# A change to a kernel

A Trainium2 kernel in raw Bass. Each change is traced through the code before it is run; then its result is given, and at the end why.

## The inputs

From the reference program:

~~~python
kernel_name = 'mk_seq_postln_d1_jaxref_r8_3904c6'
_drawn_inputs = setup_inputs
def setup_inputs(seed: int=0):
    np.random.seed(seed)
    _w = jnp.asarray
    def _L0_attn_setup():
        import jax, jax.numpy as jnp
        import numpy as np
        D_MODEL, N_HEADS, BATCH, SEQ = (128, 16, 2, 256)
        def get_freqs(seq, n_dim):
            inv_freq = 1.0 / 10000.0 ** (jnp.arange(0, n_dim, 2, dtype=jnp.float32) / n_dim)
            pos = jnp.arange(seq, dtype=jnp.float32)
            return pos[:, None] * inv_freq[None, :]
        def rope(x, freq):
            cos = jnp.cos(freq)[None, :, None, :]
            sin = jnp.sin(freq)[None, :, None, :]
            x1, x2 = (x[..., ::2], x[..., 1::2])
            r1 = x1 * cos - x2 * sin
            r2 = x1 * sin + x2 * cos
            return jnp.stack([r1, r2], axis=-1).reshape(x.shape)
        key = jax.random.key(seed)
        ks = jax.random.split(key, 5)
        w_scale = 0.01
        return {'x': jax.random.normal(ks[0], (BATCH, SEQ, D_MODEL), dtype=jnp.float32), 'qw': jax.random.normal(ks[1], (D_MODEL, D_MODEL), dtype=jnp.float32) * w_scale, 'kw': jax.random.normal(ks[2], (D_MODEL, D_MODEL), dtype=jnp.float32) * w_scale, 'vw': jax.random.normal(ks[3], (D_MODEL, D_MODEL), dtype=jnp.float32) * w_scale, 'ow': jax.random.normal(ks[4], (D_MODEL, D_MODEL), dtype=jnp.float32) * w_scale}
    _L0_attn_in = _L0_attn_setup()
    def _L0_ffn_setup():
        import jax, jax.numpy as jnp
        import numpy as np
        B, S, D, F, E, K = (4, 256, 128, 512, 4, 2)
        key = jax.random.key(seed)
        k = jax.random.split(key, 6)
        x = jax.random.normal(k[0], (B, S, D), jnp.float32)
        router_w = jax.random.normal(k[1], (D, E), jnp.float32) * D ** (-0.5)
        router_b = jnp.zeros((E,), jnp.float32)
        w1 = jax.random.normal(k[2], (E, D, F), jnp.float32) * 0.02
        w3 = jax.random.normal(k[3], (E, D, F), jnp.float32) * 0.02
        w2 = jax.random.normal(k[4], (E, F, D), jnp.float32) * 0.02
        return {'x': x, 'router_w': router_w, 'router_b': router_b, 'w1': w1, 'w3': w3, 'w2': w2}
    _L0_ffn_in = _L0_ffn_setup()
    _d = {'L0_attn_x': _L0_attn_in['x'], 'L0_attn_qw': _L0_attn_in['qw'], 'L0_attn_kw': _L0_attn_in['kw'], 'L0_attn_vw': _L0_attn_in['vw'], 'L0_attn_ow': _L0_attn_in['ow'], 'L0_ffn_router_w': _L0_ffn_in['router_w'], 'L0_ffn_router_b': _L0_ffn_in['router_b'], 'L0_ffn_w1': _L0_ffn_in['w1'], 'L0_ffn_w3': _L0_ffn_in['w3'], 'L0_ffn_w2': _L0_ffn_in['w2']}
    _x0 = _d['L0_attn_x']
    _d['L0_attn_x'] = jax.random.normal(jax.random.fold_in(jax.random.key(seed), 1), (2, 1024, 128), dtype=_x0.dtype)
    del _x0
    return _d
def setup_inputs(seed=0):
    import zlib
    import numpy as np
    out = dict(_drawn_inputs(seed))
    spreads = {'L0_ffn_router_b': (0.0, 0.8)}
    factors = {'L0_attn_qw': 8.0,
     'L0_attn_kw': 8.0,
     'L0_attn_vw': 8.0,
     'L0_attn_ow': 8.0,
     'L0_ffn_router_w': 8.0,
     'L0_ffn_w1': 6.408,
     'L0_ffn_w3': 6.392,
     'L0_ffn_w2': 6.372}
    for name, (base, spread) in spreads.items():
        noise = np.random.default_rng([zlib.crc32(name.encode()), seed]).standard_normal(out[name].shape)
        drawn = base * np.exp(spread * noise) if base else spread * noise
        out[name] = jnp.asarray(drawn.astype(out[name].dtype))
    for name, factor in factors.items():
        out[name] = (out[name] * factor).astype(out[name].dtype)
    return out
~~~

## The kernel

This version passes the check below. Parts that the changes do not touch are left out, as marked.

~~~python
from contextlib import ExitStack
import numpy as np
import concourse.bass as bass
from concourse import mybir
F32 = mybir.dt.float32
F32R = mybir.dt.float32r
BF16 = mybir.dt.bfloat16
ALU = mybir.AluOpType
ACT = mybir.ActivationFunctionType
AX = mybir.AxisListType
P = 128
B, S, D = 2, 1024, 128
H = 16
DH = D // H
E, F = 4, 512
T = B * S
EPS = 1e-5
GH = 4
QD = P // GH
NG = H // GH
GROUPS = B * NG
CH = 512
NC = S // CH
CHUNKS = T // CH
TI = CH // P
# ... lines 26 to 38 left out
FT = F // P
UNITS = E * FT
def s_width(j, half):
    return min(CH, QB * (j + 1) - half * CH)
S_UNITS = [(j // NB, prs, j, half) for j in range(S // QB) for half in range(j // NB + 1)
           for prs in (((0, 1),) if NPR * s_width(j, half) <= CH else ((0,), (1,)))]
# ... lines 45 to 48 left out
T_TILES = [(c, kt) for c in range(NC) for kt in range(TI * (c + 1))]
# ... lines 50 to 58 left out
HB = 4
# ... lines 60 to 74 left out
def stage_plan(with_s, with_t):
    s_units = S_UNITS if with_s else []
    t_units = [(u, 0) for u in T_UNITS[T_END[0]:]] if with_t else []
    def s_work(units):
        return sum(60 + len(prs) * s_width(j, half) for _, prs, j, half in units)
# ... lines 80 to 83 left out
    if not with_t:
        for unit in s_units:
            if done_s in PROJ_AT:
                plan.append(("P", PROJ_FIRST + 2 + PROJ_AT.index(done_s)))
            if done_s == V_AT:
                plan.append(("V", CHUNKS - 1))
            if done_s in T_AT:
                plan.append(("T", *T_UNITS[T_AT.index(done_s)], 1))
# ... lines 92 to 102 left out
    for x, ((c, kt, h), ahead) in enumerate(t_units):
        at = T_UNITS.index((c, kt, h)) + NT * ahead
        plan.append(("T", c, kt, h, ahead))
# ... lines 106 to 122 left out
    if not with_s:
# ... lines 124 to 126 left out
        plan += [("E", n) for n in range(E_LAST)] + [("NORM", NC - 1)]
# ... lines 128 to 132 left out
def steady_plan(order, done=0):
# ... lines 134 to 136 left out
    tiles, use, plan = iter(T_TILES[done + 1 if done else 0:]), iter(range(len(order))), []
    for letter in order:
        if letter == "s":
            plan.append(("S", *next(s_units)))
        if letter == "t":
            plan.append(("T", *next(t_units)))
        if letter == "p":
            c, kt = next(tiles)
# ... lines 145 to 154 left out
assert [sum(x[0] == k for x in STEADY) for k in ("S", "T", "PV", "MROWS", "NORM")] == [NS, NT, NPV, 2, 2]
# ... lines 156 to 159 left out
JOBS = [(s, step) for s, plan in enumerate(STAGES) for step in plan if step[0] in ("S", "MROWS", "NORM")]
JOB = {x: i for i, x in enumerate(JOBS)}
# ... lines 162 to 169 left out
PIECE = 3 * E * F // (GROUPS - 2)
# ... lines 171 to 174 left out
STAT_STEP = Y_STEP + UNITS - FT + 1
VAR_STEP = RSTD_STEP = STAT_STEP + 1
Z_STEP = VAR_STEP + 1
HEAD = Z_STEP + 1 - UNITS
assert C_STEPS <= UNITS and Y_STEP + UNITS > Z_STEP
def transformer_block(nc, x_tok, x_feat, qw, kw, vw, ow, router_w, router_b, w_all,
                      cos_t, sin_t, ident_d, mask_d, tri_d, out):
    nc.disable_value_cache = True
    ctx = ExitStack()
    with ctx:
        def sb(name, shape, dt=F32):
            return ctx.enter_context(nc.sbuf_tensor(name, shape, dt))
        def sem(name):
            return ctx.enter_context(nc.semaphore(name))
        def ps(name, *banks):
            return ctx.enter_context(nc.psum_tensor(name, [P, *banks, CH], F32))
        low = [ps(f"bank{i}") for i in range(2)]
        t_bank = [ps(f"t_bank{i}", 2) for i in range(TB)]
# ... lines 193 to 198 stand in the diff
        k_dram = nc.dram_tensor("k_scratch", (B * H * DH, PRODUCTS, S), BF16).ap()
        z_dram = nc.dram_tensor("zeros", (PARTS, S), BF16).ap()
        turns_sb = sb("turns_sb", [P, 2, S])
        cos_sb, sin_sb = turns_sb[:, 0, :], turns_sb[:, 1, :]
        ident, ident_b = sb("ident", [P, P]), sb("ident_b", [P, P], BF16)
        tri = sb("tri", [P, 2, E * E])
        wqk = sb("wqk", [P, 4, D])
        wv, wo = sb("wv", [P, D]), sb("wo", [P, D])
        rw, rb = sb("rw", [P, E]), sb("rb", [P, E])
        xT = sb("xT", [P, T])
        x_res = sb("x_res", [P, T // P, D])
        w_raw = sb("w_raw", [P, PIECE])
        w_hi, w_lo = sb("w_hi", [P, 3 * E * F], F32R), sb("w_lo", [P, 3 * E * F], F32R)
        by_sb = sb("by_sb", [P, 2, 2, CH])
# ... lines 213 to 220 left out
        early = num[:, 0:PB - 1, :, :].rearrange("p i h t -> p (i h t)").bitcast(BF16)\
            .rearrange("p (n r t) -> p n r t", n=2 * CHUNKS, r=PARTS)
        x_slots = x_res[:, :, :].rearrange("p i d -> p (i d)").rearrange("p (n t) -> p n t", t=CH)
# ... lines 224 to 239 left out
        v_tok = sb("v_tok", [P, T // P, D])
# ... lines 241 to 243 left out
        x1 = xT[:, :].rearrange("p (t d) -> p t d", d=D)
        x1_hi = [q_flat[0][:, ch * CH:(ch + 1) * CH] for ch in range(CHUNKS)]
        x1_lo = [k_flat[ch // 2][:, ch % 2 * CH:(ch % 2 + 1) * CH] for ch in range(CHUNKS)]
        stats, mv = sb("stats", [P, TI, 6]), sb("mv", [P, TI, 2])
        veps, rstd, minus_half = sb("veps", [P, TI]), sb("rstd", [P, TI]), sb("minus_half", [P, TI])
        logits = sb("logits", [P, TI, E])
        gt, ge = sb("gt", [P, TI, E, E]), sb("ge", [P, TI, E, E])
        rank, chosen = sb("rank", [P, TI, E]), sb("chosen", [P, TI, E])
        top, gate_w, second = sb("top", [P, TI]), sb("gate_w", [P, TI, E]), sb("second", [P, TI])
        gates = sb("gates", [P, T // P, E])
        hid_hi, hid_lo = q_flat[1][:, :].rearrange("p (n t) -> p n t", n=HB), sb("hid_lo", [P, HB, CH], F32R)
        hid, silu_sb, eo_sb = num[:, 0, :, :], num[:, 1, 0:2, :], num[:, 1, 2:4, :]
        y_sb, z_sb = (num[:, 2, i, :].rearrange("p (i d) -> p i d", i=TI) for i in range(2))
        ld_proj, ld_v, ld_res, ld_small = (sem(n) for n in ("ld_proj", "ld_v", "ld_res", "ld_small"))
        ld_tab = [sem(f"ld_tab{c}") for c in range(NC)]
        ld_x = [sem(f"ld_x{ch}") for ch in range(CHUNKS)]
        ld_w = sem("ld_w")
        zeros_stored = sem("zeros_stored")
        ops_filled = sem("ops_filled")
        q_loaded = [[sem(f"q_loaded{u}{c}") for c in range(NC)] for u in range(2)]
        k_loaded = [[sem(f"k_loaded{u}{c}") for c in range(NC)] for u in range(2)]
        v_laid = [sem(f"v_laid{u}") for u in range(2)]
# ... lines 266 to 271 stand in the diff
        job_ready, job_read = sem("job_ready"), sem("job_read")
        t_ready, t_exped = sem("t_ready"), sem("t_exped")
        masked, pv_done, o_copied = sem("masked"), sem("pv_done"), sem("o_copied")
        max_split, max_joined, split_step, ident_cast = sem("max_split"), sem("max_joined"), sem("split_step"), sem("ident_cast")
        rows_loaded = [sem(f"rows_loaded{c}") for c in range(NC)]
        dve_step = sem("dve_step")
        w_split, w_hi_done, causal_cleared = sem("w_split"), sem("w_hi_done"), sem("causal_cleared")
        c_mg, c_mgt, c_mgs, c_y, c_var, c_rstd, c_x1, c_x1t, c_hi, c_log, c_lo, c_tanh, c_store, c_top = (
            sem(n) for n in ("c_mg", "c_mgt", "c_mgs", "c_y", "c_var", "c_rstd", "c_x1", "c_x1t",
                             "c_hi", "c_log", "c_lo", "c_tanh", "c_store", "c_top"))
        c_done, c_x1s = sem("c_done"), sem("c_x1s")
        f_ab, f_silu, f_hid, f_hi, f_lo, f_eo, f_tr, f_y = (sem(n) for n in (
            "f_ab", "f_silu", "f_hid", "f_hi", "f_lo", "f_eo", "f_tr", "f_y"))
        f_w2 = sem("f_w2")
        c_step, f_step = sem("c_step"), sem("f_step")
        f_var, f_rstd, f_z = sem("f_var"), sem("f_rstd"), sem("f_z")
        out_stored = sem("out_stored")
        def load_table(eng, c):
            cols = slice(c * CH, (c + 1) * CH)
# ... lines 291 to 311 left out
        def _(sp):
            sp.sem_inc(out_stored, 16)
            for w, i in ((qw, 0), (kw, 2)):
                sp.dma_start(wqk[:, i, :], w).then_inc(ld_proj, 16)
            for ch in range(CHUNKS):
                sp.dma_start(xT[:, ch * CH:(ch + 1) * CH], x_feat[:, ch * CH:(ch + 1) * CH]).then_inc(ld_x[ch], 16)
                if ch == 1:
                    load_table(sp, 1)
                if ch == 0:
                    sp.dma_start(wv[:, :], vw).then_inc(ld_v, 16)
            sp.wait_ge(causal_cleared, 1)
            for dst, src in ((ident[:, :], ident_d), (causal[:, CH - QB:CH], mask_d)):
                sp.dma_start(dst, src).then_inc(ld_small, 16)
            sp.wait_ge(ops_filled, 1)
            sp.dma_start(z_dram, q_op[0][0:PARTS, 0, 0:NB, :, :].rearrange("p j i q -> p (j i q)"))\
                .then_inc(zeros_stored, 16)
            def store(n):
# ... lines 329 to 331 left out
                for part, (first, end, step) in enumerate((Q_AT, K_AT)[is_k]):
                    copies = len(range(first, end, step))
                    if n < PROJ_FIRST:
                        sp.wait_ge(part_ready[part], n + 1)
                    else:
                        sp.wait_ge(late_ready, n - PROJ_FIRST + 1)
                    sp.dma_start(dram[b * P:(b + 1) * P, first:end:step, c * CH:(c + 1) * CH],
# ... lines 339 to 342 left out
            sp.wait_ge(parts_stored[0], 2 * PARTS * 16)
            load_q(sp, 0, 0, 0, range(GH))
            for n in range(2, 2 * NC):
                store(n)
            sp.wait_ge(parts_stored[1], 2 * PARTS * 16)
            load_q(sp, 0, 0, 1, range(GH))
            load_k(sp, 0, 0, 1)
            sp.wait_ge(ops_filled, 4)
            for c in range(NC):
                load_q(sp, 1, 1, c, range(GH))
                load_k(sp, 1, 1, c)
            def send_rows(s, step, to):
                c = step[1]
                sp.wait_ge(job_read, SB + JOB[s, step] + 1)
                for h in range(GH):
                    sp.dma_start(
# ... lines 359 to 362 left out
            sp.wait_ge(zeros_stored, 16)
            for dst, src in ((wo[:, :], ow), (rw[:, :], router_w),
                             (tri[:, :, :], tri_d), (rb[:, :], router_b.partition_broadcast(P))):
                sp.dma_start(dst, src).then_inc(ld_small, 16)
            def stage(plan, s, u, load=False):
                n = s - 1
                v = 1 - u
                for step in plan:
                    if step[0] == "MROWS":
                        send_rows(s, step, u if step[1] == 0 else v)
                    if not load:
                        continue
                    if step == ("T", 1, 0, 0, 0):
                        sp.wait_ge(t_ready, NT * n + SEG_T[0])
# ... lines 377 to 383 stand in the diff
                            store(PROJ_FIRST + 1)
                    if step == ("T", 1, TI, 0, 0):
                        sp.wait_ge(t_ready, NT * n + T_END[2 * TI - 1])
                        load_k(sp, s + 1, v, 0)
                        sp.wait_ge(w_split, 1 + n)
                        sp.dma_start(w_raw[:, :], w_all[:, bass.ds(n * PIECE, PIECE)]).then_inc(ld_w, 16)
                    if step == ("END",):
                        sp.wait_ge(t_ready, NT * n + NT)
                        load_q(sp, s + 1, v, 1, range(GH))
                        load_k(sp, s + 1, v, 1)
# ... lines 394 to 406 stand in the diff
                pool.sem_inc(credit, 1)
            pool.memset(q_flat[0][:, :].bitcast(F32), 0.0).then_inc(ops_filled, 1)
            pool.memset(k_op[0][:, :, :], 1.0).then_inc(ops_filled, 1)
            def third_part(n):
                pool.wait_ge(part_ready[1], n + 1)
                pool.tensor_tensor(rope_part(n, 2), roped[:, n % 2, :], rope_part(n, 1),
                                   ALU.subtract).then_inc(part_ready[2], 1)
            def late_block(k):
                n, r = PROJ_FIRST + k // LATE_STEPS, k % LATE_STEPS
                at = n - PROJ_FIRST
                cols = slice(n // 2 % NC * CH, (n // 2 % NC + 1) * CH)
                by_cos, by_sin = late_turn[at]
                if r == 0:
                    pool.wait_ge(late_turned, at + 1)
                    ins = pool.tensor_tensor(by_cos, by_cos, cos_sb[:, cols], ALU.mult)
                if r == 1:
                    ins = pool.tensor_tensor(by_sin, by_sin, sin_sb[:, cols], ALU.mult)
# ... lines 424 to 431 left out
                if r == 4:
                    ins = pool.tensor_tensor(by_cos, by_cos, rope_part(n, 0), ALU.subtract)
                if r == 6:
                    ins = pool.tensor_tensor(rope_part(n, 2), by_cos, rope_part(n, 1), ALU.subtract)
# ... lines 436 to 449 left out
            def lay_v(g, b, u):
                pool.tensor_copy(v_op[u][:, :, :, 0:DH],
                                 v_tok[:, bass.ds(b * KT, KT), bass.ds(g * GH * DH, GH * DH)]
                                 .rearrange("p k (h d) -> p k h d", h=GH)).then_inc(v_laid[u], 1)
            def split_max(s, c):
# ... lines 455 to 464 left out
                then(pool.tensor_scalar(neg_max[:, :, :], top, -1.0, None, ALU.mult), 1)
                then(pool.tensor_copy(part[:, :, 0, :], neg_max[:, :, :]), 2)
                then(pool.tensor_tensor(rest[:, :, :], neg_max[:, :, :], part[:, :, 0, :], ALU.subtract), 3)
                then(pool.tensor_copy(part[:, :, 1, :], rest[:, :, :]), 4)
                then(pool.tensor_tensor(part[:, :, 2, :], rest[:, :, :], part[:, :, 1, :], ALU.subtract), 5)
                pool.sem_inc(max_split, 1)
            def stage(plan, n, u, split=False):
                done = 0
                for step in plan:
# ... lines 474 to 479 left out
                    if 0 <= n < GROUPS - 1 and step == ("T", 1, 1, 0, 0):
                        pool.wait_ge(pv_done, PB + NPV * n)
                        lay_v((n + 1) % NG, (n + 1) // NG, u)
                    if step[0] == "C":
                        between(0, step[1], first=True)
                    if step[0] == "E":
                        experts(0, step[1])
                    if step[0] != "T":
# ... lines 488 to 497 left out
                    if split and step == ("T", 1, 0, 1, 0):
                        pool.wait_ge(w_hi_done, n)
                        pool.tensor_tensor(w_lo[:, bass.ds((n - 1) * PIECE, PIECE)], w_raw[:, :],
                                           w_hi[:, bass.ds((n - 1) * PIECE, PIECE)].bitcast(F32), ALU.subtract)\
# ... lines 502 to 504 left out
                if n > 2:
                    third_part(n - 1)
            third_part(PROJ_FIRST - 1)
            pool.wait_ge(v_cleared, 4)
            pool.wait_ge(v_copied, NC)
            lay_v(0, 0, 0)
            stage(PROLOGUE, -1, 0)
            for n in range(GROUPS - 1):
                stage(STAGES[n + 1], n, 1 - n % 2, split=n > 0)
            def between(ch, r, first=False):
                if first and r == 9:
                    pool.wait_ge(c_x1, 1 + ch + 1)
                    pool.tensor_copy(x1[:, ch * TI:(ch + 1) * TI, :].rearrange("p i d -> p (i d)"), x1_w[:, :])\
                        .then_inc(c_store, 1)
                if r == 3:
# ... lines 520 to 526 stand in the diff
                    pool.tensor_tensor(hid_lo[:, m % HB, :], hid[:, m % HB, :], hid_hi[:, m % HB, :].bitcast(F32),
                                       ALU.subtract).then_inc(f_lo, 1)
# ... lines 529 to 534 stand in the diff
                experts(0, n)
            for i in range(0, CHUNKS - 1):
                for n in range(HEAD, HEAD + UNITS):
                    if n >= UNITS:
                        experts(i + 1, n - UNITS)
                    experts(i, n)
                    between(i + 1, n - HEAD)
            for n in range(HEAD, Z_STEP + 1):
                experts(CHUNKS - 1, n)
        @block.scalar
        def _(act):
            for credit in (c_hi, c_mgs, c_store, o_copied):
                act.sem_inc(credit, 1)
            load_table(act, 0)
            act.wait_ge(ld_proj, 32)
            for i in (0, 2):
                pair = wqk[:, i, :].rearrange("p (n two) -> p n two", two=2)
                turn = wqk[:, i + 1, :].rearrange("p (n two) -> p n two", two=2)
                act.activation(turn[:, :, 0], pair[:, :, 1], ACT.Copy, scale=-1.0)
                act.activation(turn[:, :, 1], pair[:, :, 0], ACT.Copy).then_inc(rot_ready, 1)
            def copy_v(ch):
                act.wait_ge(v_proj, ch + 1)
                act.activation(v_tok[:, ch * TI:(ch + 1) * TI, :].rearrange("p k d -> p (k d)"),
                               bank[2][:, :], ACT.Copy).then_inc(v_copied, 1)
            def second_part(n):
                act.wait_ge(rest_ready, n + 1)
                act.activation(rope_part(n, 1), roped[:, n % 2, :], ACT.Copy).then_inc(part_ready[1], 1)
            def first_part(n):
                act.wait_ge(roped_ready, n + 1)
                act.activation(rope_part(n, 0), roped[:, n % 2, :], ACT.Copy).then_inc(part_ready[0], 1)
            def copy_turns(n):
                act.wait_ge(proj_ready, n + 1)
                pair, at = 3 + 2 * (n % 2), n - PROJ_FIRST
                act.activation(late_turn[at][0], bank[pair][:, :], ACT.Copy)
                act.activation(late_turn[at][1], bank[pair + 1][:, :], ACT.Copy).then_inc(late_turned, 1)
# ... lines 570 to 582 left out
            act.activation(ident_b[:, :], ident[:, :], ACT.Copy).then_inc(ident_cast, 1)
# ... lines 584 to 593 left out
            def stage(plan, n, split=False):
                scale = float(DH) ** -0.5
                for step in plan:
                    if split and step == ("T", 1, 0, 0, 0):
                        act.wait_ge(ld_w, n * 16)
                        act.activation(w_hi[:, bass.ds((n - 1) * PIECE, PIECE)], w_raw[:, :], ACT.Copy)\
                            .then_inc(w_hi_done, 1)
                    if step[0] == "T":
# ... lines 602 to 613 left out
                    if step[0] == "OCOPY":
# ... lines 615 to 617 left out
                        act.activation(o_sb[c][:, :], o_bank[:, :], ACT.Copy).then_inc(o_copied, 1)
                    if step[0] == "C" and step[1] == 12:
                        between(0, 0, 0, step[1])
                    if step[0] == "E":
# ... lines 622 to 625 left out
            def between(ch, b, c, r):
                turns = bank[7]
                if r == 0:
                    act.wait_ge(job_read, SB + NJOBS)
                    act.wait_ge(c_mgt, 1 + ch)
                    act.activation(mg_w[:, :].rearrange("p (i g r) -> p i g r", i=TI, g=NG),
                                   merged[:, bass.ds(b * NG + 1, NG), bass.ds(c * TI, TI), :]
                                   .rearrange("p g i r -> p i g r"), ACT.Copy).then_inc(c_mg, 1)
                if r == 1:
                    act.wait_ge(c_mgt, 1 + ch + 1)
                    act.wait_ge(c_y, 1 + ch)
                    act.activation(mg_t[:, :], turns[:, :], ACT.Copy).then_inc(c_mgs, 1)
                if r == 7:
                    act.wait_ge(c_x1t, 1 + ch + 1)
                    act.activation(x1_hi[ch], turns[:, :], ACT.Copy).then_inc(c_hi, 1)
                if r == 8:
                    act.wait_ge(c_log, 1 + ch)
                    act.wait_ge(c_lo, 1 + ch + 1)
                    act.activation(x1_tw[:, :], turns[:, :], ACT.Copy).then_inc(c_x1s, 1)
                if r == 9:
                    act.wait_ge(c_x1, 1 + ch + 1)
                    act.activation(x1[:, bass.ds(ch * TI, TI), :].rearrange("p i d -> p (i d)"), x1_w[:, :], ACT.Copy)\
# ... lines 648 to 650 left out
                    act.wait_ge(c_done, ch * 2 + 1)
                    act.activation(gate_w[:, :, :], logits[:, :, :], ACT.Tanh).then_inc(c_tanh, 1)
            def experts_hi(ch, n):
                if 1 <= n <= UNITS:
                    m = n - 1
                    act.wait_ge(f_hid, ch * UNITS + m + 1 + 2)
                    act.wait_ge(f_w2, ch * UNITS + m + 1)
                    act.activation(hid_hi[:, m % HB, :], hid[:, m % HB, :], ACT.Copy).then_inc(f_hi, 1)
            def experts_silu(ch, n):
                if n < UNITS:
                    act.wait_ge(f_ab, ch * UNITS + n + 1)
                    act.wait_ge(f_hid, ch * UNITS + n + 1)
                    act.activation(silu_sb[:, n % 2, :], bank[2 * (n % 2)][:, :], ACT.Silu).then_inc(f_silu, 1)
                if n >= EO_STEP and (n - EO_STEP) % FT == 0 and n < EO_STEP + UNITS:
# ... lines 665 to 671 stand in the diff
                experts_hi(0, n)
                experts_silu(0, n)
            for i in range(0, CHUNKS - 1):
                for n in range(HEAD, HEAD + UNITS):
                    if n == HEAD + 1:
                        between(i + 1, (i + 1) // NC, (i + 1) % NC, 1)
                    experts_hi(i, n)
                    if n >= UNITS:
                        experts_hi(i + 1, n - UNITS)
                    if n != HEAD + 1:
                        between(i + 1, (i + 1) // NC, (i + 1) % NC, n - HEAD)
                    experts_silu(i, n)
                    if n >= UNITS:
                        experts_silu(i + 1, n - UNITS)
# ... lines 686 to 691 stand in the diff
                dve.sem_inc(credit, 1)
            steps = [0]
            def step_done(ins, looped=None):
                steps[0] += 1
                ins.then_inc(dve_step, 1)
                dve.wait_ge(dve_step, steps[0])
            dve.sem_inc(job_read, SB)
            dve.sem_inc(f_hid, 2)
            dve.sem_inc(f_lo, HB)
            dve.memset(causal[:, 0:CH - QB], 0.0).then_inc(causal_cleared, 1)
            for u in range(2):
                dve.memset(v_op[u][:, :, :, :], 0.0).then_inc(v_cleared, 1)
            dve.wait_ge(v_cleared, 2)
            for u in range(2):
                dve.memset(v_op[u][:, :, :, DH:DH + 1], 1.0).then_inc(v_cleared, 1)
            def first_rest(n):
                dve.wait_ge(part_ready[0], n + 1)
                dve.tensor_tensor(roped[:, n % 2, :], roped[:, n % 2, :], rope_part(n, 0), ALU.subtract)\
                    .then_inc(rest_ready, 1)
            def turns_of(n):
                c = n // 2 % NC
                cols = slice(c * CH, (c + 1) * CH)
# ... lines 714 to 719 left out
                dve.tensor_tensor(by_cos[:, n % 2, :], bank[pair][:, :], cos_sb[:, cols], ALU.mult)
                dve.tensor_tensor(by_sin[:, n % 2, :], bank[pair + 1][:, :], sin_sb[:, cols], ALU.mult)\
# ... lines 722 to 726 left out
            def third_part(n):
                dve.wait_ge(part_ready[1], n + 1)
                dve.tensor_tensor(rope_part(n, 2), roped[:, n % 2, :], rope_part(n, 1), ALU.subtract)\
# ... lines 730 to 743 left out
            def stage(plan, s, chain):
                seen, done = set(), 0
                for step in plan:
                    if step[0] == "S":
                        _, c, prs, j, half = step
                        width = s_width(j, half)
# ... lines 750 to 754 left out
                        for i, pr in enumerate(prs):
                            at = slice(i * width, (i + 1) * width)
                            if half == c:
                                if j == 0 and i == 0 and plan is PROLOGUE:
                                    dve.wait_ge(ld_small, 16 * 2)
                                ins = dve.tensor_tensor_reduce(
                                    masked_s[job % SB][:, at], ring(s, step)[:, at], causal[:, CH - width:CH],
                                    1.0, LOWEST, ALU.add, ALU.max, maxima[:, half, pr, j:j + 1])
                            else:
                                ins = dve.tensor_reduce(maxima[:, half, pr, j:j + 1], ring(s, step)[:, at],
# ... lines 765 to 775 left out
                    if step[0] == "NORM":
# ... lines 777 to 783 left out
                        dve.tensor_tensor(
                            merged[:, bass.ds(slot, 1), c * TI:(c + 1) * TI, :]
                            .rearrange("p g i (h d) -> p (g i) h d", h=GH),
                            view[:, :, :, 0:DH], rden[:, c, :, :].unsqueeze(3).broadcast_to([P, TI, GH, DH]),
                            ALU.mult).then_inc(job_read, 1)
                    if step[0] == "C":
                        between(0, step[1], first=True)
                    if step[0] == "E":
                        experts(0, step[1])
            CHAIN_0, CHAIN = 0, NC
            base = steps[0]
            stage(PROLOGUE, 0, base)
            for s in range(1, GROUPS):
                stage(STAGES[s], s, base + CHAIN_0 + (s - 1) * CHAIN)
            last_base = base + CHAIN_0 + (GROUPS - 1) * CHAIN
            def statistics(src, step_sem):
                for i in range(TI):
                    dve.bn_stats(stats[:, i, :], src(i)).then_inc(step_sem, 1)
            def variance(step_sem, chain, var_sem):
                for i in range(TI):
                    dve.wait_ge(step_sem, chain + (i + 1))
# ... lines 805 to 812 stand in the diff
                C_CHAIN = 1 + 2 * TI + 12
                turns = bank[0] if first else bank[7]
                def then(ins, k):
                    ins.then_inc(c_step, 1)
                    dve.wait_ge(c_step, ch * C_CHAIN + k)
                k = 1 + 2 * TI
                if first and r == 0:
                    dve.wait_ge(job_read, SB + LAST_JOBS)
                    dve.wait_ge(c_mgt, 1 + ch)
                    dve.tensor_copy(mg_w[:, :].rearrange("p (i g r) -> p i g r", i=TI, g=NG),
                                    merged[:, 1:1 + NG, 0:TI, :].rearrange("p g i r -> p i g r")).then_inc(c_mg, 1)
                if first and r == 1:
                    dve.wait_ge(c_mgt, 1 + ch + 1)
                    dve.wait_ge(c_y, 1 + ch)
                    dve.tensor_copy(mg_t[:, :], turns[:, :]).then_inc(c_mgs, 1)
                if r == 1:
                    dve.wait_ge(c_y, 1 + ch + 1)
                    then(dve.tensor_tensor(resid[:, :], turns[:, :],
                                           x_res[:, bass.ds(ch * TI, TI), :].rearrange("p i d -> p (i d)"), ALU.add), 1)
                if r == 2:
                    statistics(lambda i: resid[:, i * D:(i + 1) * D], c_step)
                if r == 3:
                    variance(c_step, ch * C_CHAIN + 1, c_var)
                if r == 5:
# ... lines 837 to 839 left out
                    normalise(lambda i: resid[:, i * D:(i + 1) * D], lambda i: x1_w[:, i * D:(i + 1) * D], c_x1)
# ... lines 841 to 843 left out
                if r == 7:
                    dve.wait_ge(c_hi, 1 + ch + 1)
                    dve.tensor_tensor(x1_lo[ch], turns[:, :],
                                      x1_hi[ch].bitcast(F32), ALU.subtract).then_inc(c_lo, 1)
                a = logits[:, :, :].unsqueeze(2).broadcast_to([P, TI, E, E])
                z = logits[:, :, :].unsqueeze(3).broadcast_to([P, TI, E, E])
                upper = tri[:, 0:1, :].broadcast_to([P, TI, E * E])
                lower = tri[:, 1:2, :].broadcast_to([P, TI, E * E])
# ... lines 852 to 856 left out
                if r == 9:
                    dve.wait_ge(c_log, 1 + ch + 1)
                    then(dve.tensor_tensor(logits[:, :, :], turns[:, 0:TI * E].rearrange("p (i e) -> p i e", i=TI),
                                           rb[:, :].unsqueeze(1).broadcast_to([P, TI, E]), ALU.add), k + 1)
                    then(dve.tensor_tensor(gt[:, :, :, :], a, z, ALU.is_gt), k + 2)
                    then(dve.tensor_tensor(ge[:, :, :, :], a, z, ALU.is_ge), k + 3)
                    then(dve.tensor_tensor(gt_f, gt_f, upper, ALU.mult), k + 4)
                if r == 10:
                    then(dve.tensor_tensor(ge_f, ge_f, lower, ALU.mult), k + 5)
# ... lines 866 to 868 left out
                if r == 11:
                    then(dve.tensor_scalar(chosen[:, :, :], rank[:, :, :], 1.5, None, ALU.is_lt), k + 9)
                    then(dve.tensor_tensor(logits[:, :, :], logits[:, :, :],
                                           top[:, :].unsqueeze(2).broadcast_to([P, TI, E]), ALU.subtract), k + 10)
                    then(dve.tensor_tensor(gate_w[:, :, :], logits[:, :, :], chosen[:, :, :], ALU.mult), k + 11)
                    then(dve.tensor_reduce(second[:, :], gate_w[:, :, :], AX.X, ALU.add), k + 12)
                    dve.scalar_tensor_tensor(logits[:, :, :], second[:, :].unsqueeze(2).broadcast_to([P, TI, E]), -0.5,
                                             logits[:, :, :], ALU.mult, ALU.add).then_inc(c_top, 1)
                if r == C_STEPS - 1:
                    dve.wait_ge(c_tanh, ch + 1)
                    dve.tensor_scalar(gate_w[:, :, :], gate_w[:, :, :], 0.5, 0.5, ALU.mult, ALU.add)\
                        .then_inc(c_done, 1)
                    dve.wait_ge(c_done, 1 + 2 * ch + 1)
                    dve.tensor_tensor(gates[:, bass.ds(ch * TI, TI), :], gate_w[:, :, :], chosen[:, :, :],
                                      ALU.mult).then_inc(c_done, 1)
                    dve.wait_ge(c_done, 1 + 2 * ch + 2)
            def experts(ch, n):
                if n < UNITS:
                    dve.wait_ge(f_silu, ch * UNITS + n + 1)
# ... lines 888 to 901 stand in the diff
                            y_sb[:, i, :], bank[6][:, i * D:(i + 1) * D],
                            gates[:, bass.ds(ch * TI + i, 1), e:e + 1].rearrange("p i e -> p (i e)"),
                            before, ALU.mult, ALU.add)
                    ins.then_inc(f_y, 1)
                if n == STAT_STEP:
                    dve.wait_ge(f_y, 1 + ch * E + E)
                    statistics(lambda i: y_sb[:, i, :], f_step)
                if n == VAR_STEP:
                    variance(f_step, ch * (2 * TI), f_var)
# ... lines 911 to 917 stand in the diff
            for n in range(E_LAST, HEAD):
                experts(0, n)
            for i in range(0, CHUNKS - 1):
                for n in range(HEAD, HEAD + UNITS):
                    if n >= UNITS:
                        experts(i + 1, n - UNITS)
                    experts(i, n)
                    between(i + 1, n - HEAD)
            for n in range(HEAD, Z_STEP + 1):
                experts(CHUNKS - 1, n)
        @block.tensor
        def _(pe):
            for credit in (c_mgt, c_y, c_log, c_x1t):
                pe.sem_inc(credit, 1)
            pe.wait_ge(rot_ready, 2)
            def project(n):
# ... lines 934 to 940 left out
                for turn in range(2):
                    ins = pe.matmul(bank[3 + 2 * (n % 2) + turn][:, :], wqk[:, 2 * is_k + turn, :],
                                    xT[:, ch * CH:(ch + 1) * CH], start=True, stop=True)
                ins.then_inc(proj_ready, 1)
            def project_v(ch):
# ... lines 946 to 950 left out
                for i in range(TI):
                    ins = pe.matmul(bank[2][:, i * D:(i + 1) * D],
# ... lines 953 to 964 left out
            def stage(plan, s, u, turn_u):
# ... lines 966 to 972 left out
                for step in plan:
                    if step[0] == "S":
                        _, c, prs, j, half = step
                        once(q_loaded[u][c], (2 * turn_u - 1) * (16 * GH), ("q", c))
                        once(k_loaded[u][half], turn_u * (16 * GH), ("k", half))
                        lo, width = half * CH, s_width(j, half)
                        pe.wait_ge(job_read, JOB[s, step] + 1)
                        for i, pr in enumerate(prs):
# ... lines 981 to 988 left out
                    if plan is PROLOGUE and step == ("T", 0, 0, 0, 1):
                        pe.wait_ge(v_copied, CHUNKS)
                        pe.wait_ge(late_turned, 2 * CHUNKS - PROJ_FIRST)
                    if step[0] == "T":
# ... lines 993 to 1000 left out
                        for pr in range(h, h + each):
                            for i in range(2):
                                rows = slice(i * HR, (i + 1) * HR)
# ... lines 1004 to 1033 left out
                    if step[0] == "NORM":
# ... lines 1035 to 1038 left out
                        for i in range(TI):
                            ins = pe.transpose(ring(s, step)[:, i * P:(i + 1) * P], o_sb[c][:, i * P:(i + 1) * P],
                                               ident[:, :])
# ... lines 1042 to 1044 left out
                    if step[0] == "E":
                        if step[1] == 0:
                            pe.wait_ge(c_top, 2)
                            pe.sem_inc(f_w2, HB)
                            pe.sem_inc(f_tr, 2)
# ... lines 1050 to 1054 left out
            def between(ch, r, first=False):
                turns = bank[0] if first else bank[7]
                if r == 0:
                    pe.wait_ge(c_mg, ch + 1)
                    pe.wait_ge(c_top, 1 + ch)
                    for i in range(TI):
                        ins = pe.transpose(turns[:, i * P:(i + 1) * P], mg_w[:, i * P:(i + 1) * P], ident[:, :])
                    ins.then_inc(c_mgt, 1)
                if r == 1:
                    pe.wait_ge(c_mgs, 1 + ch + 1)
                    for i in range(TI):
                        ins = pe.matmul(turns[:, i * D:(i + 1) * D], mg_t[:, i * P:(i + 1) * P], wo[:, :],
                                        start=True, stop=True)
                    ins.then_inc(c_y, 1)
                if r == 6:
                    pe.wait_ge(c_x1, 1 + ch + 1)
                    for i in range(TI):
                        ins = pe.transpose(turns[:, i * P:(i + 1) * P], x1_w[:, i * P:(i + 1) * P], ident[:, :])
                    ins.then_inc(c_x1t, 1)
                if r == 8:
                    pe.wait_ge(c_x1s, ch + 1)
                    for i in range(TI):
                        ins = pe.matmul(turns[:, i * E:(i + 1) * E], x1_tw[:, i * P:(i + 1) * P], rw[:, :],
                                        start=True, stop=True)
                    ins.then_inc(c_log, 1)
            def experts(ch, n):
                if n < UNITS:
                    if n == 0:
                        pe.wait_ge(c_lo, 1 + ch + 1)
                    pe.wait_ge(f_hid, ch * UNITS + n + 1)
                    for w in range(2):
                        at = slice(w * E * F + n * P, w * E * F + (n + 1) * P)
                        for k, (ws, xs) in enumerate(((w_hi, x1_hi), (w_hi, x1_lo), (w_lo, x1_hi))):
                            ins = pe.matmul(bank[2 * (n % 2) + w][:, :], ws[:, at], xs[ch],
                                            start=k == 0, stop=k == 2)
                    ins.then_inc(f_ab, 1)
                if W2_LAG <= n < UNITS + W2_LAG:
                    m = n - W2_LAG
                    e, f = divmod(m, FT)
                    if f == 0:
                        pe.wait_ge(f_eo, ch * E + e + 1)
                    pe.wait_ge(f_hi, ch * UNITS + m + 1)
                    at = slice(2 * E * F + m * P, 2 * E * F + (m + 1) * P)
                    for k, (ws, hs) in enumerate(((w_hi, hid_hi), (w_lo, hid_hi), (w_hi, hid_lo))):
                        if k == 2:
                            pe.wait_ge(f_lo, ch * UNITS + m + 1 + HB)
                        ins = pe.matmul(bank[4 + e % 2][:, :], ws[:, at], hs[:, m % HB, :],
                                        start=f == 0 and k == 0, stop=f == FT - 1 and k == 2)
# ... lines 1103 to 1114 stand in the diff
            stage(LAST, GROUPS, 0, 0)
            for n in range(E_LAST, HEAD):
                experts(0, n)
            pe.wait_ge(job_read, SB + NJOBS)
            for i in range(0, CHUNKS - 1):
                for n in range(HEAD, HEAD + UNITS):
                    if n >= UNITS:
                        experts(i + 1, n - UNITS)
                    experts(i, n)
                    between(i + 1, n - HEAD)
            for n in range(HEAD, Z_STEP + 1):
                experts(CHUNKS - 1, n)
def kernel(**inputs):
    import concourse.bacc as bacc
    from concourse.bass_utils import run_bass_kernel_spmd
    x = np.ascontiguousarray(inputs["L0_attn_x"])
    tokens = x.reshape(T, D)
    w1 = inputs["L0_ffn_w1"].transpose(1, 0, 2).reshape(D, E * F)
    w3 = inputs["L0_ffn_w3"].transpose(1, 0, 2).reshape(D, E * F)
    w2 = inputs["L0_ffn_w2"].reshape(E * FT, P, D).transpose(1, 0, 2).reshape(P, E * F)
    inv_freq = np.float32(1.0) / np.float32(10000.0) ** (np.arange(0, DH, 2, dtype=np.float32) / np.float32(DH))
    freq = (np.arange(S, dtype=np.float32)[:, None] * inv_freq[None, :]).astype(np.float32)
    row = (np.arange(D) % DH) // 2
    arrays = {
        "x_tok": tokens, "x_feat": np.ascontiguousarray(tokens.T),
# ... lines 1140 to 1142 left out
        "cos_t": np.cos(freq).T[row], "sin_t": np.sin(freq).T[row],
        "ident": np.eye(P, dtype=np.float32),
        "mask": np.where(np.arange(QB)[None, :] > (np.arange(P) % QB)[:, None], np.float32(MASKED), np.float32(0)),
        "tri": np.broadcast_to(np.stack([np.triu(np.ones((E, E), np.float32), 1).ravel(),
                                         np.tril(np.ones((E, E), np.float32), -1).ravel()]), (P, 2, E * E)),
# ... lines 1148 to 1152 left out
    out = nc.dram_tensor("out_tokens", (T, D), F32, kind="ExternalOutput").ap()
    transformer_block(nc, *args, out)
    r = run_bass_kernel_spmd(nc, [{f"in_{n}": a for n, a in arrays.items()}], core_ids=[0])
    return r.results[0]["out_tokens"].reshape(B, S, D)
~~~

## The check

Each version is built for the chip and then run in the instruction-level simulator with its race detector on. The run must end, and the outputs must be finite and agree with the reference within bounds. A version can fail by a data race, a semaphore race, a deadlock, NaN or inf, wrong values, a read of memory that it has not written, or a refusal by the build. The simulator fills memory that was never written with NaN and refuses most reads of bytes that still belong to an earlier tile. The race detector takes semaphore waits and drains, with what follows from them, as order. Queue order serves between TensorE's matmuls and transposes, except in the row-tile case below; on another engine it does not order a compute instruction's write after an earlier compute instruction's read, whatever the distance. It also counts as data races, when nothing orders them, two engines on one PSUM bank and 32-partition quadrant, reads included; two matmuls from different row tiles of one tiling mode into one bank and quadrant; and two Pool instructions in which different Q7 cores both read or both write the same 16 partitions, the cores being counted from each operand's start partition. A wait on an engine's compute instruction covers its earlier compute instructions. Most reads of SBUF or PSUM bytes last written under another tensor's name are refused, padding included.

## Change 1, to the kernel above

~~~diff
--- before.py
+++ after.py
@@ -193,6 +193,9 @@
         o_bank, small_bank = ps("o_bank"), ps("small_bank")
         bank = [*low, *(t[:, i, :] for t in t_bank for i in range(2)), o_bank, small_bank]
         job_bank = [low[0], low[1], small_bank]
+        def halves(ch, e):
+            parts = 2 if (ch, e) == (CHUNKS - 1, E - 1) else 1
+            return [slice(k * CH // parts, (k + 1) * CH // parts) for k in range(parts)]
         def ring(s, step):
             return small_bank if s == GROUPS else job_bank[JOB[s, step] % SB]
         q_dram = nc.dram_tensor("q_scratch", (B * H * DH, PRODUCTS, S), BF16).ap()
@@ -266,6 +269,7 @@
         rot_ready, proj_ready, turned, roped_ready, rest_ready = (sem(n) for n in (
             "rot_ready", "proj_ready", "turned", "roped_ready", "rest_ready"))
         part_ready = [sem(f"part_ready{r}") for r in range(PARTS)]
+        last_z = sem("last_z")
         late_turned, late_step, late_ready = sem("late_turned"), sem("late_step"), sem("late_ready")
         parts_stored = [sem(f"parts_stored{i}") for i in range(CHUNKS)]
         v_proj, v_cleared, v_copied = (sem(n) for n in ("v_proj", "v_cleared", "v_copied"))
@@ -377,7 +381,6 @@
                         if s + 1 == NG:
                             for ch in range(NC, CHUNKS):
                                 sp.wait_ge(parts_stored[ch], 2 * PARTS * 16)
-                            sp.dma_start(x_res[:, :, :], x_tok.rearrange("(t p) d -> p t d", p=P)).then_inc(ld_res, 16)
                         load_q(sp, s + 1, v, 0, range(GH))
                         if s == 2:
                             store(PROJ_FIRST)
@@ -394,13 +397,16 @@
                         if s == 2:
                             store(PROJ_FIRST + 2)
                             store(PROJ_FIRST + 3)
+                        if s + 1 == NG:
+                            sp.dma_start(x_res[:, :, :], x_tok.rearrange("(t p) d -> p t d", p=P)).then_inc(ld_res, 16)
             for s in range(1, GROUPS + 1):
                 stage(STAGES[s], s, s % 2, load=s < GROUPS - 1)
             for ch in range(0, CHUNKS):
+                tiles = TI // 2 if ch == CHUNKS - 1 else TI
                 sp.wait_ge(f_z, 1 + ch + 1)
-                sp.dma_start(out[bass.ds(ch * CH, CH), :].rearrange("(t p) d -> p t d", p=P), z_sb[:, :, :])\
+                sp.dma_start(out[ch * CH:ch * CH + tiles * P, :].rearrange("(t p) d -> p t d", p=P), z_sb[:, 0:tiles, :])\
                     .then_inc(out_stored, 16)
-            sp.wait_ge(out_stored, 16 * CHUNKS + 16)
+            sp.wait_ge(out_stored, 16 * (CHUNKS + 1) + 16)
         @block.gpsimd
         def _(pool):
             for credit in (w_split,):
@@ -520,7 +526,7 @@
                     pool.wait_ge(c_var, ch + 1)
                     pool.tensor_tensor(rstd[:, :], veps[:, :], minus_half[:, :], ALU.pow).then_inc(c_rstd, 1)
             def experts(ch, n):
-                if 1 <= n <= UNITS:
+                if 1 <= n <= UNITS and not (ch == CHUNKS - 1 and n == UNITS):
                     m = n - 1
                     pool.wait_ge(f_hi, ch * UNITS + m + 1)
                     pool.wait_ge(f_w2, ch * UNITS + m + 1)
@@ -529,6 +535,13 @@
                 if n == RSTD_STEP:
                     pool.wait_ge(f_var, ch + 1)
                     pool.tensor_tensor(rstd[:, :], veps[:, :], minus_half[:, :], ALU.pow).then_inc(f_rstd, 1)
+                if ch == CHUNKS - 1 and n == Z_STEP:
+                    pool.wait_ge(out_stored, ch * 16 + 16)
+                    pool.wait_ge(f_rstd, ch + 1)
+                    for i in range(TI // 2, TI):
+                        ins = pool.tensor_scalar(z_sb[:, i, :], y_sb[:, i, :], mv[:, i, 0:1], rstd[:, i:i + 1],
+                                                 ALU.subtract, ALU.mult)
+                    ins.then_inc(last_z, 1)
             pool.wait_ge(ops_filled, 6)
             stage(LAST, GROUPS - 1, 0)
             for n in range(E_LAST, HEAD):
@@ -665,7 +678,8 @@
                     e = (n - EO_STEP) // FT
                     act.wait_ge(f_w2, ch * UNITS + (FT * (e + 1) + HB))
                     act.wait_ge(f_tr, ch * E + e + 1)
-                    act.activation(eo_sb[:, e % 2, :], bank[4 + e % 2][:, :], ACT.Copy).then_inc(f_eo, 1)
+                    for half in halves(ch, e):
+                        act.activation(eo_sb[:, e % 2, half], bank[4 + e % 2][:, half], ACT.Copy).then_inc(f_eo, 1)
             act.sem_inc(f_eo, 2)
             stage(LAST, GROUPS - 1)
             for n in range(E_LAST, HEAD):
@@ -686,6 +700,9 @@
             for n in range(HEAD, Z_STEP + 1):
                 experts_hi(CHUNKS - 1, n)
                 experts_silu(CHUNKS - 1, n)
+            act.wait_ge(last_z, 1)
+            act.dma_start(out[T - CH // 2:T, :].rearrange("(t p) d -> p t d", p=P), z_sb[:, TI // 2:TI, :])\
+                .then_inc(out_stored, 16)
         @block.vector
         def _(dve):
             for credit in (c_lo, c_done, c_x1, c_top, f_y, f_z):
@@ -805,8 +822,8 @@
                     dve.bn_aggr(mv[:, i, :], stats[:, i, :]).then_inc(step_sem, 1)
                 dve.wait_ge(step_sem, chain + 2 * TI)
                 dve.tensor_scalar(veps[:, :], mv[:, :, 1], EPS, None, ALU.add).then_inc(var_sem, 1)
-            def normalise(src, dst, done_sem):
-                for i in range(TI):
+            def normalise(src, dst, done_sem, tiles=TI):
+                for i in range(tiles):
                     ins = dve.tensor_scalar(dst(i), src(i), mv[:, i, 0:1], rstd[:, i:i + 1], ALU.subtract, ALU.mult)
                 ins.then_inc(done_sem, 1)
             def between(ch, r, first=False):
@@ -888,14 +905,23 @@
                     dve.wait_ge(f_lo, ch * UNITS + n + 1)
                     dve.tensor_tensor(hid[:, n % HB, :], bank[2 * (n % 2) + 1][:, :], silu_sb[:, n % 2, :],
                                       ALU.mult).then_inc(f_hid, 1)
+                if ch == CHUNKS - 1 and n == UNITS:
+                    m = n - 1
+                    dve.wait_ge(f_lo, HB + ch * UNITS + m)
+                    dve.wait_ge(f_hi, ch * UNITS + m + 1)
+                    dve.wait_ge(f_w2, ch * UNITS + m + 1)
+                    dve.tensor_tensor(hid_lo[:, m % HB, :], hid[:, m % HB, :], hid_hi[:, m % HB, :].bitcast(F32),
+                                      ALU.subtract).then_inc(f_lo, 1)
                 if n >= Y_STEP and (n - Y_STEP) % FT == 0 and n < Y_STEP + UNITS:
                     e = (n - Y_STEP) // FT
-                    dve.wait_ge(f_tr, ch * E + e + 1 + 2)
                     dve.wait_ge(f_y, 1 + ch * E + e)
                     if e == 0:
                         dve.wait_ge(f_z, ch + 1)
                         dve.wait_ge(c_store, 1 + ch + 1)
                     for i in range(TI):
+                        for k, half in enumerate(halves(ch, e)):
+                            if i * P == half.start:
+                                dve.wait_ge(f_tr, ch * E + e + 1 + 2 + k)
                         before = y_sb[:, i, :] if e else \
                             x1[:, bass.ds(ch * TI + i, 1), :].rearrange("p i d -> p (i d)")
                         ins = dve.scalar_tensor_tensor(
@@ -911,7 +937,8 @@
                 if n == Z_STEP:
                     dve.wait_ge(out_stored, ch * 16 + 16)
                     dve.wait_ge(f_rstd, ch + 1)
-                    normalise(lambda i: y_sb[:, i, :], lambda i: z_sb[:, i, :], f_z)
+                    normalise(lambda i: y_sb[:, i, :], lambda i: z_sb[:, i, :], f_z,
+                              TI // 2 if ch == CHUNKS - 1 else TI)
             dve.wait_ge(ld_small, 16 * 6)
             dve.wait_ge(ld_res, 16)
             stage(LAST, GROUPS, last_base)
@@ -1103,12 +1130,12 @@
                     ins.then_inc(f_w2, 1)
                 if n >= TR_STEP and (n - TR_STEP) % FT == 0 and n < TR_STEP + UNITS:
                     e = (n - TR_STEP) // FT
-                    pe.wait_ge(f_eo, ch * E + e + 1 + 2)
                     pe.wait_ge(f_y, 1 + ch * E + e)
-                    for i in range(TI):
-                        ins = pe.transpose(bank[6][:, i * P:(i + 1) * P], eo_sb[:, e % 2, i * P:(i + 1) * P],
-                                           ident[:, :])
-                    ins.then_inc(f_tr, 1)
+                    for k, half in enumerate(halves(ch, e)):
+                        pe.wait_ge(f_eo, ch * E + e + 1 + 2 + k)
+                        for i in range(half.start, half.stop, P):
+                            ins = pe.transpose(bank[6][:, i:i + P], eo_sb[:, e % 2, i:i + P], ident[:, :])
+                        ins.then_inc(f_tr, 1)
             pe.wait_ge(job_read, SB + LAST_JOBS)
             pe.wait_ge(w_split, 1 + GROUPS - 2)
             pe.wait_ge(ld_small, 16 * 6)
~~~

### Trace

1. The hunks in order.
- H1: `halves(ch, e)` gives two 256-column slices for (ch, e) = (3, 3), else one slice 0:512. CHUNKS = 4, E = 4, FT = 4, UNITS = 16, TI = 4.
- H2: new semaphore `last_z`.
- H3/H4: the `x_res` load (`ld_res`) moves from step ("T",1,0,0,0) to step ("END",) of stage s = 3. The last chunk's SP store covers `z_sb[:, 0:2, :]` only. The final `out_stored` wait becomes 96.
- H5: Pool drops the last `hid_lo` subtract (ch 3, n 16) and its waits on `f_hi`, `f_w2`.
- H6: Pool normalises tiles 2, 3 of chunk 3 into `z_sb`, increments `last_z`.
- H7: ACT copies `bank[4 + e % 2]` to `eo_sb` per half, one `f_eo` increment each.
- H8: ACT issues a DMA of `z_sb[:, 2:4, :]` after `last_z`, 16 on `out_stored`.
- H9, H12: `normalise` takes `tiles`; DVE does 2 tiles for chunk 3.
- H10/H11: DVE takes over the last `hid_lo`; the `f_tr` wait before reading `bank[6]` is per half.
- H13: PE transposes into `bank[6]` per half, waiting `f_eo` and incrementing `f_tr` per half.

2. `f_eo` counts (H7, H13). Credit `act.sem_inc(f_eo, 2)`. The copy for (ch, e) brings it to 2 + 4ch + e + 1: (0,0) gives 3, (1,2) gives 9, (3,2) gives 17. For (3,3) the halves give 18 and 19. PE waits `ch * E + e + 1 + 2 + k` = 18, then 19. The w2 wait `pe.wait_ge(f_eo, ch * E + e + 1)` peaks at 16, below the split. Counts match.

3. Does ACT reading `bank[5]` in two halves meet PE? Both copies follow `act.wait_ge(f_w2, ch * UNITS + (FT * (e + 1) + HB))` = 48 + 16 + 4 = 68, which is credit 4 plus all 64 w2 units. After that PE writes only `bank[6]` in the printed code. PE reads `eo_sb[:, 1, 0:256]` after f_eo 18 while ACT writes columns 256:512: disjoint SBUF bytes. No conflict here.

4. `bank[6]`, PE side (H13), for ch 3, e 3. `pe.wait_ge(f_y, 1 + ch * E + e)` = 16: DVE's reads for e = 2 are complete. k = 0: transposes at i = 0, 128 into `bank[6][:, 0:256]`, then `f_tr` goes from 2 + 15 = 17 to 18. k = 1: `pe.wait_ge(f_eo, 19)`, transposes at i = 256, 384 into `bank[6][:, 256:512]`, `f_tr` = 19. The only wait between the two halves is on ACT's copy.

5. `bank[6]`, DVE side (H11). At i = 0, `i * P == half.start` holds for k = 0: wait `f_tr` ≥ 12 + 3 + 1 + 2 = 18. DVE then reads `bank[6][:, 0:128]` and at i = 1 `bank[6][:, 128:256]`. At i = 2, 256 == half.start for k = 1: wait 19. For every other (ch, e) there is one half, the wait at i = 0 equals the removed one, e.g. (0,0): 3.

6. Are DVE's reads at i = 0, 1 ordered against PE's k = 1 transposes? `bank[6]` is `o_bank` if TB = 2 (`[*low, t banks, o_bank, small_bank]`, index 7 in use); TB's line is left out, but every entry of `bank` is [128, 512] fp32, 2 KiB per partition, one bank. The reads wait for 18 only, so they need not follow the second half. The second half waits for f_eo 19; ACT's waits before that copy are f_w2 68 and `f_tr` ≥ 16, neither of which follows DVE's e = 3 reads. DVE's only increment for these reads is `ins.then_inc(f_y, 1)` after i = 3, itself behind f_tr 19. So neither side precedes the other. Both touch all 128 partitions, hence all four quadrants. The Trainium skill, "PSUM — Partial Sum Buffer", states that two engines on one bank and quadrant collide even at disjoint columns, and the check counts that pair as a data race. Finding: PE write and DVE read on `bank[6]` are unordered on every schedule.

7. The moved `hid_lo` (H5, H10), m = 15, slot 3. `f_lo` has credit HB = 4. DVE waits `HB + ch * UNITS + m` = 67, which is all 63 Pool increments, so its own increment is unambiguously the 68th; PE waits 48 + 15 + 1 + 4 = 68. `f_hi` ≥ 64 covers ACT's `hid_hi` write, which waited `f_hid` 66 and so covers DVE's `hid` write. `f_w2` ≥ 64 means unit 59 (m = 11, the previous slot-3 reader) is complete. Both dropped waits reappear. A cycle? f_w2 64 needs f_lo 64 from Pool and f_hi 60, and depends on W2_LAG-ordered PE steps whose constants are left out; Pool had the same wait at the same n. Operands are all SBUF from partition 0. Whether DVE may write the F32R tile: `x1_lo[ch]` is written by a like DVE subtract, its dtype line is left out.

8. Pool's normalise (H6). Reads `y_sb`, `mv`, `rstd`, all SBUF. `pool.wait_ge(f_rstd, 4)` is a wait on its own pow, which waited `f_var` 4, which follows `bn_aggr`, `bn_stats` and `f_y` 17. The write of `z_sb` tiles 2, 3 follows `out_stored` ≥ 64: credit 16 plus stores of chunks 0 to 2. No later store can be issued before this wait or DVE's equal wait passes in the case of H8; SP's chunk-3 store needs f_z 5, which follows DVE's wait at 64, but not Pool's. That store could lift the count while Pool still waits; 64 is already reached by then through the first three stores, so the value is met the same way. A semaphore complaint is possible at most, and comes at Z_STEP, later than step 6. All Pool operands start at partition 0, so each core keeps its own 16 partitions.

9. Output (H4, H8, H12). SP stores rows 1536:1792 from tiles 0:2 after f_z 5; ACT stores rows 1792:2048 from tiles 2:4 after `last_z`. Total 16 + 4·16 + 16 = 96, equal to `16 * (CHUNKS + 1) + 16`. All rows are covered once.

10. The `x_res` load (H3/H4). `x_slots` aliases `x_res`; its users are left out. The load stays on SP in the same stage, behind the `parts_stored[2..3]` waits and now also `t_ready`, so it keeps every earlier wait. The reader is held by `dve.wait_ge(ld_res, 16)`. The step ("END",) runs under `load`, true for s = 3 < 7. Moving later only adds order.

11. Weighing. Steps 2, 3, 7, 9 and 10 show no fault on the printed lines. Step 6 is certain: at the Y step of the last expert of chunk 3, DVE reads `bank[6][:, 0:256]` with nothing ordering it against PE's transposes into `bank[6][:, 256:512]`. The possible `out_stored` complaint comes later in the run. The run should stop on a PSUM bank conflict, a data race.

Verdict before the run: it fails with a data race (chance of passing: 4 in 100).

### Result

The version failed with a data race.

~~~text
PsumBankConflict: PSUM bank conflict (core 0): DVE READ(o_bank) and the earlier PE WRITE(o_bank) both use PSUM bank 6, partitions 0-31, and nothing orders them: the earlier instruction is PE instruction #1972 and engine DVE is only synchronized with PE instructions through #1970.
Prior Instruction I-6648 :  PE Matmult out=[dt.float32@o_bank_set+384:[[512, 128], [1, 128]]] in=[dt.float32@ident_set:[[128, 128], [1, 128]], dt.float32@num_set+3968:[[8192, 128], [1, 128]]] start_tensor_calc=True stop_tensor_calc=True is_transpose=True tile_size=(128, 128) tile_position=(0, 0)  update:S[f_tr]++1
Current Instruction I-3566 : DVE TensorScalarPtr wait:S[f_tr]>=18 out=[dt.float32@num_set+4096:[[8192, 128], [1, 128]]] in=[dt.float32@o_bank_set:[[512, 128], [1, 128]], dt.float32@gates_set+51:[[64, 128], [1, 1]], dt.float32@num_set+4096:[[8192, 128], [1, 128]]] op0=AluOpType.mult reverse0=False op1=AluOpType.add reverse1=False apply_transpose=False is_tensor_scalar_addr=False is_scalar_tensor_tensor=True is_tensor_tensor_scan=False negate_second_output=False 
~~~

## Trying a fix

Step 6 found this. PE #1972 is the k = 1 transpose into `bank[6]` (`o_bank`) columns 384:512; the DVE read of columns 0:128 waits only for `f_tr` >= 18, covering PE through #1970. The halves need separate banks, or one wait for both.

~~~diff
--- before.py
+++ after.py
@@ -923,8 +923,9 @@
                             if i * P == half.start:
                                 dve.wait_ge(f_tr, ch * E + e + 1 + 2 + k)
+                                flipped = bank[6 + k]
                         before = y_sb[:, i, :] if e else \
                             x1[:, bass.ds(ch * TI + i, 1), :].rearrange("p i d -> p (i d)")
                         ins = dve.scalar_tensor_tensor(
-                            y_sb[:, i, :], bank[6][:, i * D:(i + 1) * D],
+                            y_sb[:, i, :], flipped[:, i * D:(i + 1) * D],
                             gates[:, bass.ds(ch * TI + i, 1), e:e + 1].rearrange("p i e -> p (i e)"),
                             before, ALU.mult, ALU.add)
@@ -1135,5 +1136,5 @@
                         pe.wait_ge(f_eo, ch * E + e + 1 + 2 + k)
                         for i in range(half.start, half.stop, P):
-                            ins = pe.transpose(bank[6][:, i:i + P], eo_sb[:, e % 2, i:i + P], ident[:, :])
+                            ins = pe.transpose(bank[6 + k][:, i:i + P], eo_sb[:, e % 2, i:i + P], ident[:, :])
                         ins.then_inc(f_tr, 1)
             pe.wait_ge(job_read, SB + LAST_JOBS)
~~~

The second half now goes to `bank[7]`, so the DVE reads behind `f_tr` 18 share no bank with it. PE's `f_y` 16 wait follows DVE's last `between` read of `bank[7]`, and PE's `c_x1s` wait follows ACT's. No count or space total changes. The risk left is a hidden fault in the moved `x_res` load, the DVE `hid_lo` or the split store, where left-out lines matter; the `out_stored` increments look ordered after the counted ones. Chance of passing: 88 in 100.

The patched version passed the check.

The run confirms that giving the second half `bank[7]` ends the conflict; no run was made on a chip. The patch is a cure, with no wait added and the overlap of the halves kept, at the price of a second bank. The first half's reads still wait for 18 alone. No printed place shows the same slip. The moved `x_res` load, the `hid_lo` on DVE and the split store passed together and were not tested singly.

## Why change 1 failed

The Trainium skill, "PSUM — Partial Sum Buffer", gives the rule: two engines must not use one bank and quadrant unordered, even at disjoint columns. Before the change, one `f_tr` increment followed all four transposes and DVE waited for it before its first read. A chip would be harmed whenever the accesses overlap: the page reports `PSUM_COLLISION`, status 1004, and mostly wrong data for the reader (not run).

The trace in hindsight. Step 6 decided it, on the counts 18 and 19 from steps 4 and 5. One detail of step 10 is false: the `x_res` load is not newly behind `t_ready`, since its old place already followed `sp.wait_ge(t_ready, NT * n + SEG_T[0])`; the move puts it behind further waits, the last at `NT * n + NT`. Step 6 took TB = 2 from a left-out line; the message names the bank as `o_bank`, which bears it out. Step 7 (W2_LAG, dtype of `x1_lo`) and step 10 (users of `x_slots`, place of ("END",) in the plan) also rested on left-out lines. The patched version keeps those parts of the change, and the check accepts them. The complaint that step 8 called possible is none: SP's chunk-3 store follows DVE's wait at 64, and so the increments that Pool's wait counts, which makes its own increment safe beside that wait.

To carry over. When a group of PE writes into one PSUM bank is split so that another engine starts reading after the first part, check which bank the later part writes. Disjoint columns of the same bank and quadrant still need an ordering wait or a second bank.
